# A change to a kernel

A Trainium2 kernel in Tile for eight cores. Each change is traced through the code before it is run; then its result is given, and at the end why.

## The inputs

From the reference program:

~~~python
kernel_name = 'mk_adaln_d1_jaxref_r8_e18a4b'
~~~

The reference program's inputs, by name, type and shape, before any split over the cores:

~~~text
L0_attn_x: bfloat16 [2, 1024, 256]
L0_attn_Wq: bfloat16 [256, 256]
L0_attn_Wk: bfloat16 [256, 256]
L0_attn_Wv: bfloat16 [256, 256]
L0_attn_Wg1: bfloat16 [256, 16]
L0_attn_Wg2: bfloat16 [16, 256]
L0_attn_bg2: bfloat16 [256]
L0_attn_Wgate: bfloat16 [256, 256]
L0_attn_norm_w: bfloat16 [16]
L0_attn_Wo: bfloat16 [256, 256]
L0_ffn_gate_w: bfloat16 [8, 256]
L0_ffn_expert_fc1: bfloat16 [8, 176, 256]
L0_ffn_expert_fc2: bfloat16 [8, 176, 256]
L0_ffn_expert_proj: bfloat16 [8, 256, 176]
L0_ffn_shared_fc1: bfloat16 [704, 256]
L0_ffn_shared_fc2: bfloat16 [704, 256]
L0_ffn_shared_proj: bfloat16 [256, 704]
L0_ffn_shared_gate_w: bfloat16 [1, 256]
L0_c: bfloat16 [2, 256]
L0_wmod: bfloat16 [256, 1536]
~~~

## The kernel

This version passes the check below. Parts that the changes do not touch are left out, as marked.

~~~python
import numpy as np
from concourse import bass, mybir
AF = mybir.ActivationFunctionType
ALU = mybir.AluOpType
AX = mybir.AxisListType
BF = mybir.dt.bfloat16
F32 = mybir.dt.float32
GROUPS = [list(range(8))]
EPS = 1e-5
C_ID = 0
C_U = 128
C_X0 = 256
C_X1 = 264
C_SU = 272
C_S1 = 400
C_BK = 528
C_RP = 656
C_CM = 784
C_ME = 848
C_N = 850
SEL_N = 17 * 128
def _tables():
# ... lines 23 to 49 left out
def input_shard_spec():
    e = ("core_a", "core_b", "hbm")
    return {
        "L0_attn_x": ("core_a", ("core_b", "hbm"), None),
        "L0_c": ("core_a", None),
        "L0_ffn_expert_fc1": (e, None, None),
        "L0_ffn_expert_fc2": (e, None, None),
        "L0_ffn_expert_proj": (e, None, None),
    }
def kernel(tc, ins, outs):
# ... lines 60 to 63 left out
    ctab_d = nc.inline_tensor(ctab.astype(ml_dtypes.bfloat16), name="ctab")
    sel_d = nc.inline_tensor(sel.astype(ml_dtypes.bfloat16), name="seltab")
    V, S, T, G = nc.vector, nc.scalar, nc.tensor, nc.gpsimd
    ET = mybir.EngineType
    with tc.sbuf_pool(name="sb", bufs=1) as sb, tc.psum_pool(name="ps", bufs=6) as pp, \
            tc.psum_pool(name="pso", bufs=1) as po, tc.sbuf_pool(name="wk", bufs=4) as wk, \
            tc.manual_schedule(engines={ET.PE, ET.Activation, ET.DVE, ET.Pool, ET.SP}):
        def ps(shape, name, dt=F32):
            return pp.tile(shape, dt, name=name, tag="ps")
        def sbt(shape, name, dt=BF):
            return sb.tile(shape, dt, name=name)
        mine = [sbt([128, 768], f"mine{i}") for i in range(2)]
        W = [sbt([128, 8, 768], f"W{i}") for i in range(2)]
        st = sbt([128, 66], "st", F32)
        ST = sbt([128, 8, 66], "ST", F32)
        yt = [sbt([128, 256], "y0"), sbt([128, 128], "y1a"), sbt([128, 128], "y1b")]
        YT = [sbt([128, 8, 256], f"Y{t}") for t in range(2)]
        with tc.collective(replica_groups=GROUPS, shared_outs=[W[0][:], W[1][:], ST[:], YT[0][:], YT[1][:]], sems=6) as cc:
            S.preload_act_table_set("natural_log_exp_and_others")
            D = nc.sync
# ... lines 84 to 97 left out
            bg2 = sbt([1, 256], "bg2")
            D.dma_start(out=bg2[:], in_=ins["L0_attn_bg2"][:].unsqueeze(0))
            def wload(key, name):
                t = sbt([128, 2, 256], name)
                D.dma_start(out=t[:], in_=ins[key].rearrange("(k p) n -> p k n", p=128))
                return t
            wk_ = wload("L0_attn_Wk", "wk_")
            fA = sbt([128, 2, 256], "fA")
            fB = sbt([128, 2, 256], "fB")
            pAB = sbt([128, 2, 256], "pAB")
            e1, e2 = ins["L0_ffn_expert_fc1"][0], ins["L0_ffn_expert_fc2"][0]
            D.dma_start(out=fA[:, 0, :], in_=e1[0:128, :])
            D.dma_start(out=fA[:, 1, :], in_=e2[0:128, :])
            D.dma_start(out=pAB[:, :, 0:176], in_=ins["L0_ffn_expert_proj"][0].rearrange("(k p) f -> p k f", p=128))
            wv = wload("L0_attn_Wv", "wv")
            D.dma_start(out=ct[:, 272:C_N], in_=ctab_d[:, 272:C_N])
            D.dma_start(out=wm[:, :, 512:1536], in_=wmd[:, :, 512:1536])
            wq = wload("L0_attn_Wq", "wq")
            wgate = wload("L0_attn_Wgate", "wgate")
            D.dma_start(out=fB[0:48, 0, :], in_=e1[128:176, :])
            D.dma_start(out=fB[0:48, 1, :], in_=e2[128:176, :])
            gw = sbt([9, 256], "gw")
            D.dma_start(out=gw[0:8, :], in_=ins["L0_ffn_gate_w"][:, :])
            D.dma_start(out=gw[8:9, :], in_=ins["L0_ffn_shared_gate_w"][:, :])
            nw = sbt([16, 1], "nw")
            D.dma_start(out=nw[:], in_=ins["L0_attn_norm_w"][:].unsqueeze(1))
            wo = wload("L0_attn_Wo", "wo")
# ... lines 125 to 156 left out
            PD = po.tile([128, 512], F32, name="PD", tag="O0")
            def dummy(n, N=512, to=None):
                to = ps([128, 512], "PE") if to is None else to
                for _ in range(n):
                    T.matmul(to[:, 0:N], dm[:, 0:128], dm[:, 0:N], start=True, stop=True)
            dummy(9, to=PD)
            bs = sbt([128, 2, 6], "bs", F32)
            mv = sbt([128, 2, 2], "mv", F32)
            ce = sbt([128, 2], "ce", F32)
            S.activation(ce[:], cT[:], AF.Exp, scale=-1.0)
            for t in range(2):
                V.bn_stats(out=bs[:, t, :], in_=x[:, t, :])
# ... lines 169 to 185 left out
            G.tensor_copy(out=idf[:], in_=idn)
            def modcol(b0, name):
                m = ps([128, 4], "pm")
                for j in range(4):
                    for k in range(2):
                        T.matmul(m[:, j:j + 1], wm[:, k, b0 + 128 * j:b0 + 128 * j + 128], sT[:, k:k + 1], start=(k == 0), stop=(k == 1))
                o = sbt([128, 4], name, F32)
                V.tensor_copy(out=o[:, 0:2], in_=m[:, 0:2])
                V.tensor_scalar(out=o[:, 2:4], in0=m[:, 2:4], scalar1=1.0, scalar2=None, op0=ALU.add)
                return o
            m1 = modcol(0, "m1")
            wgp = ps([16, 2, 128], "wgp", BF)
            for k in range(2):
                T.transpose(wgp[:, k, :], wg1[:, k, :], idn)
            wg1T = sbt([16, 2, 128], "wg1T")
            S.activation(wg1T[:], wgp[:], AF.Copy, scale=-1.0)
            xT = ps([128, 2, 256], "xT", BF)
            for t in range(2):
                for k in range(2):
                    T.transpose(xT[:, k, t * 128:t * 128 + 128], xn[:, t, k * 128:k * 128 + 128], idn)
            wgf = ps([128, 2, 256], "wgf")
            for k in range(2):
                T.matmul(wgf[:, k, :], wg1T[:, k, :], wg2[:], start=True, stop=True)
            Wg = sbt([128, 2, 256], "Wg")
            nz = [ps([128, 256], f"nz{t}") for t in range(2)]
            for t in range(2):
                T.matmul(nz[t][:], nrow[:], bg2[:], start=True, stop=False)
            dummy(1, to=PD)
            hT = sbt([128, 2, 256], "hT")
            V.tensor_scalar(out=hT[:, 0, :], in0=xT[:, 0, :], scalar1=m1[:, 2:3], scalar2=m1[:, 0:1], op0=ALU.mult, op1=ALU.add)
            S.activation(hT[:, 1, :], xT[:, 1, :], AF.Identity, scale=m1[:, 3:4], bias=m1[:, 1:2])
            V.tensor_copy(out=Wg[:, 0, :], in_=wgf[:, 0, :])
            S.copy(out=Wg[:, 1, :], in_=wgf[:, 1, :])
            for t in range(2):
                for k in range(2):
                    T.matmul(nz[t][:], hT[:, k, t * 128:t * 128 + 128], Wg[:, k, :], start=False, stop=(k == 1))
            uu = sbt([128, 2, 256], "uu", F32)
            sp = sbt([128, 2, 256], "sp")
            for t in range(2):
                V.tensor_scalar(out=uu[:, t, :], in0=nz[t][:], scalar1=40.0, scalar2=None, op0=ALU.min)
            for t in range(2):
                S.activation(uu[:, t, :], uu[:, t, :], AF.Exp)
                S.activation(uu[:, t, :], uu[:, t, :], AF.Ln, bias=1.0)
            kt = ps([128, 2, 256], "kt")
            for t in range(2):
                for k in range(2):
                    T.matmul(kt[:, t, :], hT[:, k, t * 128:t * 128 + 128], wk_[:, k, :], start=(k == 0), stop=(k == 1))
            tA = ps([128, 768], "tA", BF)
            for i in range(2):
                for k in range(2):
                    T.transpose(tA[:, (2 * i + k) * 128:(2 * i + k) * 128 + 128], fA[:, i, k * 128:k * 128 + 128], idn)
            for k in range(2):
                T.transpose(tA[:, 512 + 128 * k:640 + 128 * k], pAB[:, k, 0:128], idn)
            vp = ps([128, 2, 256], "vp")
            for t in range(2):
                for k in range(2):
                    T.matmul(vp[:, t, :], hT[:, k, t * 128:t * 128 + 128], wv[:, k, :], start=(k == 0), stop=(k == 1))
            V.tensor_copy(out=mine[0][:], in_=tA[:])
            for t in range(2):
                V.tensor_tensor(out=sp[:, t, :], in0=uu[:, t, :], in1=nz[t][:], op=ALU.max)
            vt = sbt([128, 2, 256], "vt")
            S.copy(out=vt[:], in_=vp[:])
            ga_s = sbt([128, 2, 256], "ga_s", F32)
            ga_a = sbt([128, 2, 256], "ga_a", F32)
            gax = sbt([128, 2, 256], "gax", F32)
            H = ps([128, 2, 256], "H")
            T.matmul(H[:, 0, :], ct[:, C_SU:C_SU + 128], sp[:, 0, :], start=True, stop=False)
            T.matmul(H[:, 0, :], ct[:, C_S1:C_S1 + 128], sp[:, 1, :], start=False, stop=True)
            T.matmul(H[:, 1, :], ct[:, C_SU:C_SU + 128], sp[:, 1, :], start=True, stop=True)
            Mp = ps([128, 66], "Mp")
            for k in range(2):
# ... lines 257 to 259 left out
            for k in range(2):
                for t in range(2):
                    T.matmul(gt[k][:, t * 128:t * 128 + 128], sp[:, t, k * 128:k * 128 + 128], ct[:, C_U:C_U + 128], start=True, stop=True)
                for t in range(2):
                    cx = C_X0 if t == 0 else C_X1
                    T.matmul(gt[k][:, 256:264], sp[:, t, k * 128:k * 128 + 128], ct[:, cx:cx + 8], start=(t == 0), stop=(t == 1))
            kT = ps([128, 2, 256], "kT")
            for m in range(2):
                for k in range(2):
                    T.matmul(kT[:, m, :], wk_[:, k, m * 128:m * 128 + 128], hT[:, k, :], start=(k == 0), stop=(k == 1))
            eH = sbt([128, 2, 256], "eH", F32)
            Ke = sbt([128, 2, 256], "Ke")
            for t in range(2):
                S.activation(eH[:, t, :], H[:, t, :], AF.Exp)
            for t in range(2):
                V.tensor_tensor(out=Ke[:, t, :], in0=kt[:, t, :], in1=eH[:, t, :], op=ALU.mult)
            S.activation(st[:, 64:66], Mp[:, 64:66], AF.Exp)
            for k in range(2):
                for t in range(2):
                    for r in range(4):
                        c0 = k * 128 + 32 * r
                        T.matmul(Mp[32 * r:32 * r + 32, 32 * k:32 * k + 32], Ke[:, t, c0:c0 + 32], vt[:, t, c0:c0 + 32], start=(t == 0), stop=(t == 1))
            for e in range(2):
                G.tensor_copy(out=Vz[:, e].rearrange("p t (h e v) -> p (t h) e v", e=2, v=16)[:, :, e, :],
                              in_=vt[:].rearrange("p t (h e v) -> p (t h) e v", e=2, v=16)[:, :, e, :])
            eG = sbt([128, 2, 264], "eG", F32)
            eN = sbt([128, 2, 256], "eN", F32)
            Kh = sbt([128, 2, 256], "Kh")
            Qh = sbt([128, 2, 256], "Qh")
            for k in range(2):
                S.activation(eN[:, k, :], gt[k][:, 0:256], AF.Exp, scale=-1.0)
            V.tensor_tensor(out=Kh[:, 0, :], in0=kT[:, 0, :], in1=eN[:, 0, :], op=ALU.mult)
            V.tensor_tensor(out=st[:, 0:64].rearrange("p (k e v) -> p k e v", k=2, e=2), in0=Mp[:, 0:64].rearrange("p (k e v) -> p k e v", k=2, e=2),
                            in1=me[:].unsqueeze(1).unsqueeze(3).to_broadcast([128, 2, 2, 16]), op=ALU.mult)
            incS = cc.remote_dma_broadcast_einops(ST[:], st[:], remote_sem=cc.sems[1], repeat="R p f -> S p R f")
            incA = cc.remote_dma_broadcast_einops(W[0][:], mine[0][:], remote_sem=cc.sems[0], repeat="R p f -> S p R f")
            V.tensor_tensor(out=Kh[:, 1, :], in0=kT[:, 1, :], in1=eN[:, 1, :], op=ALU.mult)
            qT = ps([128, 2, 256], "qT")
            for m in range(2):
                for k in range(2):
                    T.matmul(qT[:, m, :], wq[:, k, m * 128:m * 128 + 128], hT[:, k, :], start=(k == 0), stop=(k == 1))
            for k in range(2):
                S.activation(eG[:, k, :], gt[k][:], AF.Exp)
            kp = ps([128, 2, 256], "kp", BF)
            for k in range(2):
                for t in range(2):
                    T.transpose(kp[:, t, k * 128:k * 128 + 128], Kh[:, k, t * 128:t * 128 + 128], idn)
            for k in range(2):
                V.tensor_tensor(out=Qh[:, k, :], in0=qT[:, k, :], in1=eG[:, k, 0:256], op=ALU.mult)
            Kt = sbt([128, 2, 256], "Kt")
            S.copy(out=Kt[:], in_=kp[:])
            Qe = sbt([128, 2, 2, 256], "Qe")
            V.tensor_scalar(out=Qe[:, 0], in0=Qh[:], scalar1=me[:, 0:1], scalar2=None, op0=ALU.mult)
            V.tensor_scalar(out=Qe[:, 1], in0=Qh[:], scalar1=me[:, 1:2], scalar2=None, op0=ALU.mult)
            fq = sbt([128, 3, 2, 2], "fq", F32)
            G.tensor_tensor(out=fq[:], in0=eG[:, :, 256:259].rearrange("p k c -> p c k").unsqueeze(3).to_broadcast([128, 3, 2, 2]),
                            in1=me[:].unsqueeze(1).unsqueeze(1).to_broadcast([128, 3, 2, 2]), op=ALU.mult)
            gp = ps([128, 2, 256], "gp")
            for m in range(2):
                for k in range(2):
                    T.matmul(gp[:, m, :], wgate[:, k, m * 128:m * 128 + 128], hT[:, k, :], start=(k == 0), stop=(k == 1))
            ge = sbt([128, 2, 256], "ge", F32)
            gl = sbt([128, 2, 256], "gl", F32)
            S.copy(out=gl[:], in_=gp[:])
            S.activation(ge[:], gl[:], AF.Relu, bias=c40[:])
            S.activation(ge[:], ge[:], AF.Exp, scale=-1.0, bias=c40[:])
            tB = ps([128, 768], "tB", BF)
            for i in range(2):
                for k in range(2):
                    T.transpose(tB[:, (2 * i + k) * 128:(2 * i + k) * 128 + 128], fB[:, i, k * 128:k * 128 + 128], idn)
            for k in range(2):
                T.transpose(tB[:, 512 + 128 * k:640 + 128 * k], pAB[:, k, 128:256], idn)
            KV = [ps([128, 2, 2, 32], f"KV{cp}") for cp in range(2)]
            for t in range(2):
                for k in range(2):
                    for cp in range(2):
                        if t + cp == 2:
                            continue
                        P = slice(64 * cp, 64 * cp + 64)
# ... lines 339 to 347 left out
            AT = [ps([128, 2, 2, 2, 64], f"AT{r}") for r in range(4)]
            for t in range(2):
                for cp in range(2):
                    c0 = 128 * t + 64 * cp
                    for k in range(2):
                        for r in range(4):
                            T.matmul(AT[r][64 * cp:64 * cp + 64, t, k, :, :], Kh[32 * r:32 * r + 32, k, c0:c0 + 64],
                                     Qe[32 * r:32 * r + 32, :, k, c0:c0 + 64], start=True, stop=True)
            gab = ps([128, 2, 256], "gab")
            for i, b0 in enumerate((512, 1280)):
                for k in range(2):
                    T.matmul(gab[:, i, :], sTb[:, k, :], wm[:, k, b0:b0 + 256], start=(k == 0), stop=(k == 1))
            Sr = sbt([128, 3, 2, 32], "Sr")
            G.tensor_tensor(out=Sr[:].rearrange("p c k (e v) -> p (c k e) v", v=16), in0=Ts[:].rearrange("p c k (e v) -> p (c k e) v", v=16),
                            in1=fq[:].rearrange("p c k e -> p (c k e)").unsqueeze(2).to_broadcast([128, 12, 16]), op=ALU.mult)
            cm = ct[:, C_CM:C_CM + 64]
            Am = sbt([128, 4, 8, 64], "Am")
            Ae = sbt([128, 2, 8, 64], "Ae")
            cmb = cm.unsqueeze(1).to_broadcast([128, 8, 64])
            for r in (3, 2):
                S.copy(out=Ae[:, r - 2], in_=AT[r][:].rearrange("p t k e l -> p (t k e) l"))
            G.tensor_tensor(out=Am[:, 3], in0=Ae[:, 1], in1=cmb, op=ALU.mult)
            for r in (0, 1):
                V.tensor_tensor(out=Am[:, r], in0=AT[r][:].rearrange("p t k e l -> p (t k e) l"), in1=cmb, op=ALU.mult)
            V.tensor_tensor(out=Am[:, 2], in0=Ae[:, 0], in1=cmb, op=ALU.mult)
            S.copy(out=mine[1][:], in_=tB[:])
            incB = cc.remote_dma_broadcast_einops(W[1][:], mine[1][:], remote_sem=cc.sems[2], repeat="R p f -> S p R f")
            S.activation(ge[:], ge[:], AF.Ln, bias=1.0)
            S.activation(ge[:], ge[:], AF.Exp, scale=-1.0)
            S.activation(ga_a[:], gab[:], AF.Abs, scale=2.0)
            Qg = sbt([128, 2, 256], "Qg")
            for k in range(2):
                G.tensor_tensor(out=Qg[:, k, :].rearrange("p (c t l) -> p c t l", t=2, c=2), in0=Qh[:, k, :].rearrange("p (t c l) -> p c t l", t=2, c=2),
                                in1=eG[:, k, 260:264].rearrange("p (t c) -> p c t", t=2).unsqueeze(3).to_broadcast([128, 2, 2, 64]), op=ALU.mult)
            O = [po.tile([128, 2, 128], F32, name=f"O{t}", tag=f"O{t}") for t in range(2)]
            def av(r):
                for t in range(2):
                    for k in range(2):
                        for e in range(2):
                            for cp in range(2):
                                P = slice(64 * cp, 64 * cp + 64)
                                T.matmul(O[cp][32 * r:32 * r + 32, k, 64 * t:64 * t + 64], Vz[P, e, t, k * 128 + 32 * r:k * 128 + 32 * r + 32],
                                         Am[P, r, t * 4 + k * 2 + e, :], start=(t == 0 and k == 0 and e == 0), stop=False)
# ... lines 391 to 394 left out
            for c in range(1, 4):
                t, cp = c // 2, c % 2
                for k in range(2):
                    for r in range(4):
                        R = slice(32 * r, 32 * r + 32)
                        T.matmul(O[cp][R, k, 64 * t:64 * t + 64], Sr[R, c - 1, k, :], Qh[R, k, 128 * t + 64 * cp:128 * t + 64 * cp + 64], start=False, stop=False)
            wH = sbt([128, 256], "wH")
            wHp = sbt([64, 256], "wHp")
            tHH = ps([128, 2, 256], "tHH", BF)
            tH = tHH[:, 0, :].rearrange("p (a f) -> p a f", f=64)
            for i in range(2):
                for k in range(2):
                    T.transpose(tH[:, 2 * i + k, :], fH[:, i, k * 128:k * 128 + 128], idn[0:64, 0:64])
            for k in range(2):
                T.transpose(tHH[0:64, 1, 128 * k:128 * k + 128], pH[:, k, :], idn)
            nwp = ps([128, 1], "nwp")
            T.matmul(nwp[:], ct[0:16, C_RP:C_RP + 128], nw[:], start=True, stop=True)
            gwp = ps([128, 2, 16], "gwp", BF)
            for k in range(2):
                T.transpose(gwp[:, k, 0:9], gw[:, k * 128:k * 128 + 128], idn[0:9, 0:9])
            m2 = modcol(768, "m2")
            gwT = sbt([128, 2, 9], "gwT", F32)
            V.tensor_copy(out=gwT[:], in_=gwp[:, :, 0:9])
            gwm = sbt([128, 2, 9], "gwm", F32)
            V.tensor_tensor(out=gwm[:], in0=gwT[:], in1=m2[:, 2:4].unsqueeze(2).to_broadcast([128, 2, 9]), op=ALU.mult)
            nwf = sbt([128, 1], "nwf", F32)
            V.tensor_copy(out=nwf[:], in_=nwp[:])
            dummy(2)
            cc.wait_inc(cc.sems[1], incS, acquire=[ST[:]])
            V.tensor_copy(out=Tq[:, 1:4, :], in_=ST[:, bass.ds(base, 3), :])
            for j in (2, 3):
                for k in range(2):
                    V.scalar_tensor_tensor(out=Tq[:, j, 32 * k:32 * k + 32], in0=Tq[:, j - 1, 32 * k:32 * k + 32], scalar=Tq[:, j, 64 + k:65 + k],
                                           in1=Tq[:, j, 32 * k:32 * k + 32], op0=ALU.mult, op1=ALU.add)
            S0b = sbt([128, 2, 32], "S0b")
            V.tensor_copy(out=S0b[:].rearrange("p k f -> p (k f)").unsqueeze(1), in_=Tq[:, bass.ds(quart, 1), 0:64])
            for t in range(2):
                for k in range(2):
                    for r in range(4):
                        R = slice(32 * r, 32 * r + 32)
                        T.matmul(O[t][R, k, :], S0b[R, k, :], Qg[R, k, t * 128:t * 128 + 128], start=False, stop=(k == 1))
            S.copy(out=wH[:], in_=tHH[:, 0, :])
            gs = sbt([128, 2, 256], "gs")
            V.scalar_tensor_tensor(out=gs[:], in0=gl[:], scalar=nwf[:], in1=ge[:], op0=ALU.mult, op1=ALU.mult)
            V.tensor_scalar(out=ga_s[:], in0=gab[:], scalar1=0.0, scalar2=0.5, op0=ALU.is_ge, op1=ALU.subtract)
            V.scalar_tensor_tensor(out=gax[:], in0=ga_a[:], scalar=0.5, in1=ga_s[:], op0=ALU.max, op1=ALU.mult)
            wog = sbt([128, 2, 256], "wog")
            G.tensor_tensor(out=wog[:], in0=wo[:], in1=gax[:, 0:1, :].to_broadcast([128, 2, 256]), op=ALU.mult)
            V.tensor_tensor(out=wHp[:], in0=tHH[0:64, 1, :], in1=gax[0:64, 1, :], op=ALU.mult)
            cc.wait_inc(cc.sems[0], incA, acquire=[W[0][:]])
            cc.wait_inc(cc.sems[2], incB, acquire=[W[1][:]])
            for w in range(2):
                for r0 in (0, 4):
                    G.tensor_tensor(out=W[w][:, r0:r0 + 4, 512:768], in0=W[w][:, r0:r0 + 4, 512:768],
                                    in1=gax[:, 1:2, :].to_broadcast([128, 4, 256]), op=ALU.mult)
            sq = sbt([128, 2, 2, 128], "sq")
            rr = sbt([128, 2, 2, 128], "rr", F32)
# ... lines 452 to 464 left out
            for t in range(2):
                V.tensor_tensor(out=og0[:, t].rearrange("p k (u l) -> p k u l", u=2), in0=O[t][:].rearrange("p k (u l) -> p k u l", u=2),
                                in1=gs[:].rearrange("p k (u c l) -> p c k u l", u=2, c=2)[:, t], op=ALU.mult)
            ssl = []
            for t in range(2):
                ss = ps([128, 2, 128], "ss")
                ssl.append(ss)
                for k in range(2):
                    T.matmul(ss[:, k, :], ct[:, C_BK:C_BK + 128], sq[:, t, k, :], start=True, stop=True)
            for t in range(2):
                S.activation(rr[:, t], ssl[t][:], AF.Ln, bias=eps[:])
# ... lines 476 to 484 left out
            for t in range(2):
                V.tensor_tensor(out=og[:, t], in0=og0[:, t], in1=rb[:, t], op=ALU.mult)
                At = ps([128, 256], "At")
                Atl.append(At)
                for k in range(2):
                    T.matmul(At[:], og[:, t, k, :], wog[:, k, :], start=(k == 0), stop=(k == 1))
            dummy(6)
            b2 = sbt([128, 2, 6], "b2", F32)
            def rstd2(t):
                V.bn_aggr(out=mv2[:, t, :], in_=b2[:, t, :])
                S.activation(rs2[:, t:t + 1], mv2[:, t, 1:2], AF.Ln, bias=eps[:])
                S.activation(rs2[:, t:t + 1], rs2[:, t:t + 1], AF.Exp, scale=-0.5)
            V.tensor_tensor(out=x1[:, 0, :], in0=Atl[0][:], in1=xr[:, 0, :], op=ALU.add)
            V.bn_stats(out=b2[:, 0, :], in_=x1[:, 0, :])
# ... lines 499 to 504 left out
            def post3(t):
                V.tensor_scalar(out=xb[:, t, :], in0=x1[:, t, :], scalar1=mv2[:, t, 0:1], scalar2=rs2[:, t:t + 1], op0=ALU.subtract, op1=ALU.mult)
            def post4(t):
                hp = ps([128, 2, 128], "hp", BF)
                for k in range(2):
                    T.transpose(hp[:, k, :], xb[:, t, k * 128:k * 128 + 128], idn)
                for k in range(2):
                    V.tensor_scalar(out=h2[:, k, t * 128:t * 128 + 128], in0=hp[:, k, :], scalar1=m2[:, 2 + k:3 + k], scalar2=m2[:, k:k + 1], op0=ALU.mult, op1=ALU.add)
            lg = []
            def router_mm():
                l = ps([128, 2, 16], "lg")
                lg.append(l)
                for t in range(2):
                    for k in range(2):
                        T.matmul(l[:, t, 0:9], x1T[:, t, k, :], gwc[:, k, :], start=(k == 0), stop=(k == 1))
            def router_T(t):
                hf = ps([128, 2, 128], "hf")
                for k in range(2):
                    T.transpose(hf[:, k, :], x1[:, t, k * 128:k * 128 + 128], idf[:])
                if t == 0:
                    S.copy(out=x1T[:, t], in_=hf[:])
                else:
                    V.tensor_copy(out=x1T[:, t], in_=hf[:])
            combT = sbt([9, 2, 128], "combT")
            def w2(n, name, dt=F32):
                return sbt([128, 2, n], name, dt)
            l9, m8, dd, th, tsg, den, ex, sm, mk = (w2(n, nm) for n, nm in ((9, "l9"), (8, "m8"), (8, "dd"), (8, "th"), (1, "tsg"), (8, "den"), (8, "ex"), (1, "sm"), (8, "mk")))
            cb = w2(9, "cb", BF)
            def router_a():
                V.tensor_tensor(out=l9[:], in0=lg[0][:, :, 0:9], in1=rs2[:].unsqueeze(2).to_broadcast([128, 2, 9]), op=ALU.mult)
                V.tensor_tensor(out=l9[:], in0=l9[:], in1=krow[:].unsqueeze(1).to_broadcast([128, 2, 9]), op=ALU.add)
                for t in range(2):
                    V.max(out=m8[:, t, :], in_=l9[:, t, 0:8])
                V.tensor_tensor(out=dd[:], in0=l9[:, :, 0:8], in1=m8[:, :, 0:1].to_broadcast([128, 2, 8]), op=ALU.subtract)
                S.activation(th[:], dd[:], AF.Tanh, scale=0.5)
                S.activation(tsg[:], l9[:, :, 8:9], AF.Tanh, scale=0.5)
            def router_b():
                V.tensor_scalar(out=den[:], in0=th[:], scalar1=-1.0, scalar2=1.0, op0=ALU.mult, op1=ALU.add)
                V.reciprocal(out=den[:], in_=den[:])
                V.scalar_tensor_tensor(out=ex[:], in0=th[:], scalar=1.0, in1=den[:], op0=ALU.add, op1=ALU.mult)
                V.tensor_reduce(out=sm[:], in_=ex[:], op=ALU.add, axis=AX.X)
                V.reciprocal(out=sm[:], in_=sm[:])
                V.tensor_tensor(out=mk[:], in0=l9[:, :, 0:8], in1=m8[:, :, 1:2].to_broadcast([128, 2, 8]), op=ALU.is_ge)
                V.tensor_tensor(out=mk[:], in0=mk[:], in1=ex[:], op=ALU.mult)
                V.tensor_tensor(out=cb[:, :, 0:8], in0=mk[:], in1=sm[:].to_broadcast([128, 2, 8]), op=ALU.mult)
                V.tensor_scalar(out=cb[:, :, 8:9], in0=tsg[:], scalar1=0.5, scalar2=0.5, op0=ALU.mult, op1=ALU.add)
            def router_c():
                ctp = ps([9, 2, 128], "ctp", BF)
                for t in range(2):
                    T.transpose(ctp[:, t, :], cb[:, t, :], idn)
                V.tensor_copy(out=combT[:], in_=ctp[:])
            MO = {}
            GR = [(0, 0), (0, 4), (1, 0), (1, 4)]
            def up(t, g, us):
                w, r0 = GR[g]
                hh = [ps([128, 4, 128], f"h{i}") for i in range(2)]
                for i in range(2):
                    for j in range(4):
                        for k in range(2):
                            T.matmul(hh[i][:, j, :], W[w][:, r0 + j, (2 * i + k) * 128:(2 * i + k) * 128 + 128], h2[:, k, t * 128:t * 128 + 128],
                                     start=(k == 0), stop=(k == 1))
                s = wk.tile([128, 4, 128], BF, name="s", tag="s")
                S.activation(s[:], hh[0][:], AF.Silu)
                us.append((s, hh[1]))
            def u_mul(t, g, us):
                s, h = us[g]
                u = sbt([128, 4, 128], f"u{t}{g}")
                V.tensor_tensor(out=u[:], in0=s[:], in1=h[:], op=ALU.mult)
                us[g] = u
            def uph(t, us):
                h1 = ps([64, 2, 128], "h1h")
                for i in range(2):
                    for k in range(2):
                        T.matmul(h1[:, i, :], wH[:, (2 * i + k) * 64:(2 * i + k) * 64 + 64], h2[:, k, t * 128:t * 128 + 128], start=(k == 0), stop=(k == 1))
                s = wk.tile([64, 128], BF, name="sh", tag="sh")
                S.activation(s[:], h1[:, 0, :], AF.Silu)
                u = sbt([64, 128], f"uh{t}")
                V.tensor_tensor(out=u[:], in0=s[:], in1=h1[:, 1, :], op=ALU.mult)
                us.append(u)
            def comb(t, g, us):
                w, r0 = GR[g]
                cp_ = ps([128, 4, 128], "cbp")
                for j in range(4):
                    q = 8 * w + r0 + j
                    T.matmul(cp_[:, j, :], sel_s[:, q * 128:q * 128 + 128], combT[:, t, :], start=True, stop=True)
                cs = wk.tile([128, 4, 128], BF, name="cs", tag="cs")
                S.copy(out=cs[:], in_=cp_[:])
                V.tensor_tensor(out=us[g][:], in0=us[g][:], in1=cs[:], op=ALU.mult)
            def combh(t, us):
                cp_ = ps([64, 128], "cbh")
                T.matmul(cp_[:], sel_s[:, 16 * 128:16 * 128 + 64], combT[:, t, :], start=True, stop=True)
                V.tensor_tensor(out=us[4][:], in0=us[4][:], in1=cp_[:], op=ALU.mult)
            def down(t, g, us, first=False, last=False, cols=slice(0, 256)):
                if first and t not in MO:
                    MO[t] = po.tile([128, 256], F32, name=f"MO{t}", tag=f"O{t}")
                d = slice(512 + cols.start, 512 + cols.stop)
                if g == 4:
                    T.matmul(MO[t][:, cols], us[4][:], wHp[:, cols], start=first, stop=last)
                    return
                w, r0 = GR[g]
                for j in range(4):
                    T.matmul(MO[t][:, cols], us[g][:, j, :], W[w][:, r0 + j, d], start=(first and j == 0), stop=(last and j == 3))
            od = out.rearrange("b t c -> (b t) c").rearrange("(r t u l) c -> t u l r c", t=2, u=2, l=64)
            def store(u, cols):
                for t, eng in ((0, nc.sync), (1, S)):
                    eng.dma_start(out=od[t, u, :, :, cols], in_=YT[u][64 * t:64 * t + 64, :, cols])
            incY = [0, 0]
            def fin(i, t, cols):
                y = yt[i]
                V.tensor_tensor(out=y[:], in0=MO[t][:, cols], in1=x1[:, t, cols], op=ALU.add)
                incY[t] += 0
                iy = cc.remote_dma_broadcast_einops(YT[t][:, :, cols], y[:], remote_sem=cc.sems[3 + i], repeat="R p f -> S p R f")
                return iy
# ... lines 618 to 628 left out
            router_mm()
            u_mul(0, 2, u0)
            router_a()
            up(0, 3, u0)
            u_mul(0, 3, u0)
            uph(0, u0)
            router_b()
            up(1, 0, u1)
            u_mul(1, 0, u1)
            router_c()
            comb(0, 0, u0)
            comb(0, 1, u0)
            up(1, 1, u1)
            u_mul(1, 1, u1)
            comb(0, 2, u0)
            comb(0, 3, u0)
            combh(0, u0)
            up(1, 2, u1)
            u_mul(1, 2, u1)
            down(0, 0, u0, first=True)
            down(0, 1, u0)
            down(0, 2, u0)
            down(0, 3, u0)
            down(0, 4, u0, last=True)
            A = slice(0, 256)
            i0 = fin(0, 0, A)
            up(1, 3, u1)
            u_mul(1, 3, u1)
            comb(1, 0, u1)
            comb(1, 1, u1)
            uph(1, u1)
            comb(1, 2, u1)
            comb(1, 3, u1)
            combh(1, u1)
            cc.wait_inc(cc.sems[3], i0, acquire=[YT[0][:]])
            store(0, slice(0, 256))
            ii = []
            for i, cols in ((1, slice(0, 128)), (2, slice(128, 256))):
                down(1, 0, u1, first=True, cols=cols)
                for g in range(1, 5):
                    down(1, g, u1, last=(g == 4), cols=cols)
                ii.append(fin(i, 1, cols))
            for i, cols in ((0, slice(0, 128)), (1, slice(128, 256))):
                cc.wait_inc(cc.sems[4 + i], ii[i], acquire=[YT[1][:, :, cols]])
                store(1, cols)
~~~

## The check

Each version is built for the chip and then run in the instruction-level simulator with its race detector on. The run must end, and the outputs must be finite and agree with the reference within bounds. A version can fail by a data race, a semaphore race, a deadlock, NaN or inf, wrong values, a read of memory that it has not written, or a refusal by the build. The simulator fills memory that was never written with NaN and refuses most reads of bytes that still belong to an earlier tile. Tile gives a tile its slot at its first write; tiles of one tag take their slots in the order in which the code first writes them, while other ready work may be reordered; a deadlock over slots is found when the kernel is built.

## Change 1, to the kernel above

~~~diff
--- before.py
+++ after.py
@@ -102,6 +102,11 @@
                 D.dma_start(out=t[:], in_=ins[key].rearrange("(k p) n -> p k n", p=128))
                 return t
             wk_ = wload("L0_attn_Wk", "wk_")
+            wv = wload("L0_attn_Wv", "wv")
+            D.dma_start(out=ct[:, 272:C_N], in_=ctab_d[:, 272:C_N])
+            D.dma_start(out=wm[:, :, 512:1536], in_=wmd[:, :, 512:1536])
+            wq = wload("L0_attn_Wq", "wq")
+            wgate = wload("L0_attn_Wgate", "wgate")
             fA = sbt([128, 2, 256], "fA")
             fB = sbt([128, 2, 256], "fB")
             pAB = sbt([128, 2, 256], "pAB")
@@ -109,11 +114,6 @@
             D.dma_start(out=fA[:, 0, :], in_=e1[0:128, :])
             D.dma_start(out=fA[:, 1, :], in_=e2[0:128, :])
             D.dma_start(out=pAB[:, :, 0:176], in_=ins["L0_ffn_expert_proj"][0].rearrange("(k p) f -> p k f", p=128))
-            wv = wload("L0_attn_Wv", "wv")
-            D.dma_start(out=ct[:, 272:C_N], in_=ctab_d[:, 272:C_N])
-            D.dma_start(out=wm[:, :, 512:1536], in_=wmd[:, :, 512:1536])
-            wq = wload("L0_attn_Wq", "wq")
-            wgate = wload("L0_attn_Wgate", "wgate")
             D.dma_start(out=fB[0:48, 0, :], in_=e1[128:176, :])
             D.dma_start(out=fB[0:48, 1, :], in_=e2[128:176, :])
             gw = sbt([9, 256], "gw")
@@ -159,7 +159,7 @@
                 to = ps([128, 512], "PE") if to is None else to
                 for _ in range(n):
                     T.matmul(to[:, 0:N], dm[:, 0:128], dm[:, 0:N], start=True, stop=True)
-            dummy(9, to=PD)
+            dummy(8, to=PD)
             bs = sbt([128, 2, 6], "bs", F32)
             mv = sbt([128, 2, 2], "mv", F32)
             ce = sbt([128, 2], "ce", F32)
@@ -193,20 +193,21 @@
                 V.tensor_copy(out=o[:, 0:2], in_=m[:, 0:2])
                 V.tensor_scalar(out=o[:, 2:4], in0=m[:, 2:4], scalar1=1.0, scalar2=None, op0=ALU.add)
                 return o
-            m1 = modcol(0, "m1")
             wgp = ps([16, 2, 128], "wgp", BF)
             for k in range(2):
                 T.transpose(wgp[:, k, :], wg1[:, k, :], idn)
             wg1T = sbt([16, 2, 128], "wg1T")
             S.activation(wg1T[:], wgp[:], AF.Copy, scale=-1.0)
-            xT = ps([128, 2, 256], "xT", BF)
-            for t in range(2):
-                for k in range(2):
-                    T.transpose(xT[:, k, t * 128:t * 128 + 128], xn[:, t, k * 128:k * 128 + 128], idn)
+            m1 = modcol(0, "m1")
             wgf = ps([128, 2, 256], "wgf")
             for k in range(2):
                 T.matmul(wgf[:, k, :], wg1T[:, k, :], wg2[:], start=True, stop=True)
             Wg = sbt([128, 2, 256], "Wg")
+            S.copy(out=Wg[:], in_=wgf[:])
+            xT = ps([128, 2, 256], "xT", BF)
+            for t in range(2):
+                for k in range(2):
+                    T.transpose(xT[:, k, t * 128:t * 128 + 128], xn[:, t, k * 128:k * 128 + 128], idn)
             nz = [ps([128, 256], f"nz{t}") for t in range(2)]
             for t in range(2):
                 T.matmul(nz[t][:], nrow[:], bg2[:], start=True, stop=False)
@@ -214,8 +215,6 @@
             hT = sbt([128, 2, 256], "hT")
             V.tensor_scalar(out=hT[:, 0, :], in0=xT[:, 0, :], scalar1=m1[:, 2:3], scalar2=m1[:, 0:1], op0=ALU.mult, op1=ALU.add)
             S.activation(hT[:, 1, :], xT[:, 1, :], AF.Identity, scale=m1[:, 3:4], bias=m1[:, 1:2])
-            V.tensor_copy(out=Wg[:, 0, :], in_=wgf[:, 0, :])
-            S.copy(out=Wg[:, 1, :], in_=wgf[:, 1, :])
             for t in range(2):
                 for k in range(2):
                     T.matmul(nz[t][:], hT[:, k, t * 128:t * 128 + 128], Wg[:, k, :], start=False, stop=(k == 1))
@@ -230,24 +229,24 @@
             for t in range(2):
                 for k in range(2):
                     T.matmul(kt[:, t, :], hT[:, k, t * 128:t * 128 + 128], wk_[:, k, :], start=(k == 0), stop=(k == 1))
-            tA = ps([128, 768], "tA", BF)
-            for i in range(2):
-                for k in range(2):
-                    T.transpose(tA[:, (2 * i + k) * 128:(2 * i + k) * 128 + 128], fA[:, i, k * 128:k * 128 + 128], idn)
-            for k in range(2):
-                T.transpose(tA[:, 512 + 128 * k:640 + 128 * k], pAB[:, k, 0:128], idn)
             vp = ps([128, 2, 256], "vp")
             for t in range(2):
                 for k in range(2):
                     T.matmul(vp[:, t, :], hT[:, k, t * 128:t * 128 + 128], wv[:, k, :], start=(k == 0), stop=(k == 1))
-            V.tensor_copy(out=mine[0][:], in_=tA[:])
+            gm0 = ps([128, 256], "gm0")
+            for k in range(2):
+                T.matmul(gm0[:], sTb[:, k, :], wm[:, k, 512:512 + 256], start=(k == 0), stop=(k == 1))
+            dummy(1, to=PD)
             for t in range(2):
                 V.tensor_tensor(out=sp[:, t, :], in0=uu[:, t, :], in1=nz[t][:], op=ALU.max)
+            ga_s = sbt([128, 2, 256], "ga_s", F32)
+            ga_a = sbt([128, 2, 256], "ga_a", F32)
+            gab2 = sbt([128, 2, 256], "gab2", F32)
+            gax = sbt([128, 2, 256], "gax", F32)
+            S.copy(out=gab2[:, 0, :], in_=gm0[:])
+            S.activation(ga_a[:, 0, :], gm0[:], AF.Abs, scale=2.0)
             vt = sbt([128, 2, 256], "vt")
             S.copy(out=vt[:], in_=vp[:])
-            ga_s = sbt([128, 2, 256], "ga_s", F32)
-            ga_a = sbt([128, 2, 256], "ga_a", F32)
-            gax = sbt([128, 2, 256], "gax", F32)
             H = ps([128, 2, 256], "H")
             T.matmul(H[:, 0, :], ct[:, C_SU:C_SU + 128], sp[:, 0, :], start=True, stop=False)
             T.matmul(H[:, 0, :], ct[:, C_S1:C_S1 + 128], sp[:, 1, :], start=False, stop=True)
@@ -267,6 +266,12 @@
             for m in range(2):
                 for k in range(2):
                     T.matmul(kT[:, m, :], wk_[:, k, m * 128:m * 128 + 128], hT[:, k, :], start=(k == 0), stop=(k == 1))
+            tA = ps([128, 768], "tA", BF)
+            for i in range(2):
+                for k in range(2):
+                    T.transpose(tA[:, (2 * i + k) * 128:(2 * i + k) * 128 + 128], fA[:, i, k * 128:k * 128 + 128], idn)
+            for k in range(2):
+                T.transpose(tA[:, 512 + 128 * k:640 + 128 * k], pAB[:, k, 0:128], idn)
             eH = sbt([128, 2, 256], "eH", F32)
             Ke = sbt([128, 2, 256], "Ke")
             for t in range(2):
@@ -279,9 +284,8 @@
                     for r in range(4):
                         c0 = k * 128 + 32 * r
                         T.matmul(Mp[32 * r:32 * r + 32, 32 * k:32 * k + 32], Ke[:, t, c0:c0 + 32], vt[:, t, c0:c0 + 32], start=(t == 0), stop=(t == 1))
-            for e in range(2):
-                G.tensor_copy(out=Vz[:, e].rearrange("p t (h e v) -> p (t h) e v", e=2, v=16)[:, :, e, :],
-                              in_=vt[:].rearrange("p t (h e v) -> p (t h) e v", e=2, v=16)[:, :, e, :])
+            G.tensor_scalar(out=ga_s[:, 0, :], in0=gab2[:, 0, :], scalar1=0.0, scalar2=0.5, op0=ALU.is_ge, op1=ALU.subtract)
+            G.tensor_scalar(out=ga_a[:, 0, :], in0=ga_a[:, 0, :], scalar1=0.5, scalar2=None, op0=ALU.max)
             eG = sbt([128, 2, 264], "eG", F32)
             eN = sbt([128, 2, 256], "eN", F32)
             Kh = sbt([128, 2, 256], "Kh")
@@ -294,35 +298,46 @@
             incS = cc.remote_dma_broadcast_einops(ST[:], st[:], remote_sem=cc.sems[1], repeat="R p f -> S p R f")
             incA = cc.remote_dma_broadcast_einops(W[0][:], mine[0][:], remote_sem=cc.sems[0], repeat="R p f -> S p R f")
             V.tensor_tensor(out=Kh[:, 1, :], in0=kT[:, 1, :], in1=eN[:, 1, :], op=ALU.mult)
+            gp = ps([128, 2, 256], "gp")
+            for m in range(2):
+                for k in range(2):
+                    T.matmul(gp[:, m, :], wgate[:, k, m * 128:m * 128 + 128], hT[:, k, :], start=(k == 0), stop=(k == 1))
             qT = ps([128, 2, 256], "qT")
             for m in range(2):
                 for k in range(2):
                     T.matmul(qT[:, m, :], wq[:, k, m * 128:m * 128 + 128], hT[:, k, :], start=(k == 0), stop=(k == 1))
             for k in range(2):
                 S.activation(eG[:, k, :], gt[k][:], AF.Exp)
+            S.copy(out=mine[0][:], in_=tA[:])
             kp = ps([128, 2, 256], "kp", BF)
             for k in range(2):
                 for t in range(2):
                     T.transpose(kp[:, t, k * 128:k * 128 + 128], Kh[:, k, t * 128:t * 128 + 128], idn)
             for k in range(2):
                 V.tensor_tensor(out=Qh[:, k, :], in0=qT[:, k, :], in1=eG[:, k, 0:256], op=ALU.mult)
+            ge = sbt([128, 2, 256], "ge", F32)
+            gl = sbt([128, 2, 256], "gl", F32)
+            S.copy(out=gl[:], in_=gp[:])
             Kt = sbt([128, 2, 256], "Kt")
             S.copy(out=Kt[:], in_=kp[:])
+            S.activation(ge[:], gl[:], AF.Relu, bias=c40[:])
+            S.activation(ge[:], ge[:], AF.Exp, scale=-1.0, bias=c40[:])
             Qe = sbt([128, 2, 2, 256], "Qe")
             V.tensor_scalar(out=Qe[:, 0], in0=Qh[:], scalar1=me[:, 0:1], scalar2=None, op0=ALU.mult)
             V.tensor_scalar(out=Qe[:, 1], in0=Qh[:], scalar1=me[:, 1:2], scalar2=None, op0=ALU.mult)
             fq = sbt([128, 3, 2, 2], "fq", F32)
             G.tensor_tensor(out=fq[:], in0=eG[:, :, 256:259].rearrange("p k c -> p c k").unsqueeze(3).to_broadcast([128, 3, 2, 2]),
                             in1=me[:].unsqueeze(1).unsqueeze(1).to_broadcast([128, 3, 2, 2]), op=ALU.mult)
-            gp = ps([128, 2, 256], "gp")
-            for m in range(2):
-                for k in range(2):
-                    T.matmul(gp[:, m, :], wgate[:, k, m * 128:m * 128 + 128], hT[:, k, :], start=(k == 0), stop=(k == 1))
-            ge = sbt([128, 2, 256], "ge", F32)
-            gl = sbt([128, 2, 256], "gl", F32)
-            S.copy(out=gl[:], in_=gp[:])
-            S.activation(ge[:], gl[:], AF.Relu, bias=c40[:])
-            S.activation(ge[:], ge[:], AF.Exp, scale=-1.0, bias=c40[:])
+            for e in range(2):
+                G.tensor_copy(out=Vz[:, e].rearrange("p t (h e v) -> p (t h) e v", e=2, v=16)[:, :, e, :],
+                              in_=vt[:].rearrange("p t (h e v) -> p (t h) e v", e=2, v=16)[:, :, e, :])
+            G.tensor_tensor(out=gax[:, 0, :], in0=ga_a[:, 0, :], in1=ga_s[:, 0, :], op=ALU.mult)
+            Qg = sbt([128, 2, 256], "Qg")
+            for k in range(2):
+                G.tensor_tensor(out=Qg[:, k, :].rearrange("p (c t l) -> p c t l", t=2, c=2), in0=Qh[:, k, :].rearrange("p (t c l) -> p c t l", t=2, c=2),
+                                in1=eG[:, k, 260:264].rearrange("p (t c) -> p c t", t=2).unsqueeze(3).to_broadcast([128, 2, 2, 64]), op=ALU.mult)
+            wog = sbt([128, 2, 256], "wog")
+            G.tensor_tensor(out=wog[:], in0=wo[:], in1=gax[:, 0:1, :].to_broadcast([128, 2, 256]), op=ALU.mult)
             tB = ps([128, 768], "tB", BF)
             for i in range(2):
                 for k in range(2):
@@ -353,10 +368,15 @@
                         for r in range(4):
                             T.matmul(AT[r][64 * cp:64 * cp + 64, t, k, :, :], Kh[32 * r:32 * r + 32, k, c0:c0 + 64],
                                      Qe[32 * r:32 * r + 32, :, k, c0:c0 + 64], start=True, stop=True)
-            gab = ps([128, 2, 256], "gab")
-            for i, b0 in enumerate((512, 1280)):
-                for k in range(2):
-                    T.matmul(gab[:, i, :], sTb[:, k, :], wm[:, k, b0:b0 + 256], start=(k == 0), stop=(k == 1))
+            nwp = ps([128, 1], "nwp")
+            T.matmul(nwp[:], ct[0:16, C_RP:C_RP + 128], nw[:], start=True, stop=True)
+            gwp = ps([128, 2, 16], "gwp", BF)
+            for k in range(2):
+                T.transpose(gwp[:, k, 0:9], gw[:, k * 128:k * 128 + 128], idn[0:9, 0:9])
+            gm1 = ps([128, 256], "gm1")
+            for k in range(2):
+                T.matmul(gm1[:], sTb[:, k, :], wm[:, k, 1280:1280 + 256], start=(k == 0), stop=(k == 1))
+            dummy(2)
             Sr = sbt([128, 3, 2, 32], "Sr")
             G.tensor_tensor(out=Sr[:].rearrange("p c k (e v) -> p (c k e) v", v=16), in0=Ts[:].rearrange("p c k (e v) -> p (c k e) v", v=16),
                             in1=fq[:].rearrange("p c k e -> p (c k e)").unsqueeze(2).to_broadcast([128, 12, 16]), op=ALU.mult)
@@ -371,14 +391,11 @@
                 V.tensor_tensor(out=Am[:, r], in0=AT[r][:].rearrange("p t k e l -> p (t k e) l"), in1=cmb, op=ALU.mult)
             V.tensor_tensor(out=Am[:, 2], in0=Ae[:, 0], in1=cmb, op=ALU.mult)
             S.copy(out=mine[1][:], in_=tB[:])
+            S.copy(out=gab2[:, 1, :], in_=gm1[:])
+            S.activation(ga_a[:, 1, :], gm1[:], AF.Abs, scale=2.0)
             incB = cc.remote_dma_broadcast_einops(W[1][:], mine[1][:], remote_sem=cc.sems[2], repeat="R p f -> S p R f")
             S.activation(ge[:], ge[:], AF.Ln, bias=1.0)
             S.activation(ge[:], ge[:], AF.Exp, scale=-1.0)
-            S.activation(ga_a[:], gab[:], AF.Abs, scale=2.0)
-            Qg = sbt([128, 2, 256], "Qg")
-            for k in range(2):
-                G.tensor_tensor(out=Qg[:, k, :].rearrange("p (c t l) -> p c t l", t=2, c=2), in0=Qh[:, k, :].rearrange("p (t c l) -> p c t l", t=2, c=2),
-                                in1=eG[:, k, 260:264].rearrange("p (t c) -> p c t", t=2).unsqueeze(3).to_broadcast([128, 2, 2, 64]), op=ALU.mult)
             O = [po.tile([128, 2, 128], F32, name=f"O{t}", tag=f"O{t}") for t in range(2)]
             def av(r):
                 for t in range(2):
@@ -398,29 +415,9 @@
                     for r in range(4):
                         R = slice(32 * r, 32 * r + 32)
                         T.matmul(O[cp][R, k, 64 * t:64 * t + 64], Sr[R, c - 1, k, :], Qh[R, k, 128 * t + 64 * cp:128 * t + 64 * cp + 64], start=False, stop=False)
-            wH = sbt([128, 256], "wH")
-            wHp = sbt([64, 256], "wHp")
-            tHH = ps([128, 2, 256], "tHH", BF)
-            tH = tHH[:, 0, :].rearrange("p (a f) -> p a f", f=64)
-            for i in range(2):
-                for k in range(2):
-                    T.transpose(tH[:, 2 * i + k, :], fH[:, i, k * 128:k * 128 + 128], idn[0:64, 0:64])
-            for k in range(2):
-                T.transpose(tHH[0:64, 1, 128 * k:128 * k + 128], pH[:, k, :], idn)
-            nwp = ps([128, 1], "nwp")
-            T.matmul(nwp[:], ct[0:16, C_RP:C_RP + 128], nw[:], start=True, stop=True)
-            gwp = ps([128, 2, 16], "gwp", BF)
-            for k in range(2):
-                T.transpose(gwp[:, k, 0:9], gw[:, k * 128:k * 128 + 128], idn[0:9, 0:9])
-            m2 = modcol(768, "m2")
-            gwT = sbt([128, 2, 9], "gwT", F32)
-            V.tensor_copy(out=gwT[:], in_=gwp[:, :, 0:9])
-            gwm = sbt([128, 2, 9], "gwm", F32)
-            V.tensor_tensor(out=gwm[:], in0=gwT[:], in1=m2[:, 2:4].unsqueeze(2).to_broadcast([128, 2, 9]), op=ALU.mult)
+            cc.wait_inc(cc.sems[1], incS, acquire=[ST[:]])
             nwf = sbt([128, 1], "nwf", F32)
             V.tensor_copy(out=nwf[:], in_=nwp[:])
-            dummy(2)
-            cc.wait_inc(cc.sems[1], incS, acquire=[ST[:]])
             V.tensor_copy(out=Tq[:, 1:4, :], in_=ST[:, bass.ds(base, 3), :])
             for j in (2, 3):
                 for k in range(2):
@@ -433,16 +430,13 @@
                     for r in range(4):
                         R = slice(32 * r, 32 * r + 32)
                         T.matmul(O[t][R, k, :], S0b[R, k, :], Qg[R, k, t * 128:t * 128 + 128], start=False, stop=(k == 1))
-            S.copy(out=wH[:], in_=tHH[:, 0, :])
             gs = sbt([128, 2, 256], "gs")
             V.scalar_tensor_tensor(out=gs[:], in0=gl[:], scalar=nwf[:], in1=ge[:], op0=ALU.mult, op1=ALU.mult)
-            V.tensor_scalar(out=ga_s[:], in0=gab[:], scalar1=0.0, scalar2=0.5, op0=ALU.is_ge, op1=ALU.subtract)
-            V.scalar_tensor_tensor(out=gax[:], in0=ga_a[:], scalar=0.5, in1=ga_s[:], op0=ALU.max, op1=ALU.mult)
-            wog = sbt([128, 2, 256], "wog")
-            G.tensor_tensor(out=wog[:], in0=wo[:], in1=gax[:, 0:1, :].to_broadcast([128, 2, 256]), op=ALU.mult)
-            V.tensor_tensor(out=wHp[:], in0=tHH[0:64, 1, :], in1=gax[0:64, 1, :], op=ALU.mult)
             cc.wait_inc(cc.sems[0], incA, acquire=[W[0][:]])
             cc.wait_inc(cc.sems[2], incB, acquire=[W[1][:]])
+            G.tensor_scalar(out=ga_s[:, 1, :], in0=gab2[:, 1, :], scalar1=0.0, scalar2=0.5, op0=ALU.is_ge, op1=ALU.subtract)
+            G.tensor_scalar(out=ga_a[:, 1, :], in0=ga_a[:, 1, :], scalar1=0.5, scalar2=None, op0=ALU.max)
+            G.tensor_tensor(out=gax[:, 1, :], in0=ga_a[:, 1, :], in1=ga_s[:, 1, :], op=ALU.mult)
             for w in range(2):
                 for r0 in (0, 4):
                     G.tensor_tensor(out=W[w][:, r0:r0 + 4, 512:768], in0=W[w][:, r0:r0 + 4, 512:768],
@@ -465,6 +459,11 @@
             for t in range(2):
                 V.tensor_tensor(out=og0[:, t].rearrange("p k (u l) -> p k u l", u=2), in0=O[t][:].rearrange("p k (u l) -> p k u l", u=2),
                                 in1=gs[:].rearrange("p k (u c l) -> p c k u l", u=2, c=2)[:, t], op=ALU.mult)
+            m2 = modcol(768, "m2")
+            gwT = sbt([128, 2, 9], "gwT", F32)
+            V.tensor_copy(out=gwT[:], in_=gwp[:, :, 0:9])
+            gwm = sbt([128, 2, 9], "gwm", F32)
+            V.tensor_tensor(out=gwm[:], in0=gwT[:], in1=m2[:, 2:4].unsqueeze(2).to_broadcast([128, 2, 9]), op=ALU.mult)
             ssl = []
             for t in range(2):
                 ss = ps([128, 2, 128], "ss")
@@ -488,7 +487,17 @@
                 Atl.append(At)
                 for k in range(2):
                     T.matmul(At[:], og[:, t, k, :], wog[:, k, :], start=(k == 0), stop=(k == 1))
-            dummy(6)
+            wH = sbt([128, 256], "wH")
+            wHp = sbt([64, 256], "wHp")
+            tHH = ps([128, 2, 256], "tHH", BF)
+            tH = tHH[:, 0, :].rearrange("p (a f) -> p a f", f=64)
+            for i in range(2):
+                for k in range(2):
+                    T.transpose(tH[:, 2 * i + k, :], fH[:, i, k * 128:k * 128 + 128], idn[0:64, 0:64])
+            for k in range(2):
+                T.transpose(tHH[0:64, 1, 128 * k:128 * k + 128], pH[:, k, :], idn)
+            S.copy(out=wH[:], in_=tHH[:, 0, :])
+            dummy(4)
             b2 = sbt([128, 2, 6], "b2", F32)
             def rstd2(t):
                 V.bn_aggr(out=mv2[:, t, :], in_=b2[:, t, :])
@@ -632,34 +641,35 @@
             up(0, 3, u0)
             u_mul(0, 3, u0)
             uph(0, u0)
+            up(1, 0, u1)
             router_b()
-            up(1, 0, u1)
             u_mul(1, 0, u1)
-            router_c()
-            comb(0, 0, u0)
-            comb(0, 1, u0)
             up(1, 1, u1)
             u_mul(1, 1, u1)
+            up(1, 2, u1)
+            router_c()
+            u_mul(1, 2, u1)
+            V.tensor_tensor(out=wHp[:], in0=tHH[0:64, 1, :], in1=gax[0:64, 1, :], op=ALU.mult)
+            comb(0, 0, u0)
+            up(1, 3, u1)
+            comb(0, 1, u0)
+            u_mul(1, 3, u1)
+            uph(1, u1)
             comb(0, 2, u0)
             comb(0, 3, u0)
             combh(0, u0)
-            up(1, 2, u1)
-            u_mul(1, 2, u1)
             down(0, 0, u0, first=True)
+            comb(1, 0, u1)
             down(0, 1, u0)
+            comb(1, 1, u1)
             down(0, 2, u0)
+            comb(1, 2, u1)
             down(0, 3, u0)
             down(0, 4, u0, last=True)
+            comb(1, 3, u1)
+            combh(1, u1)
             A = slice(0, 256)
             i0 = fin(0, 0, A)
-            up(1, 3, u1)
-            u_mul(1, 3, u1)
-            comb(1, 0, u1)
-            comb(1, 1, u1)
-            uph(1, u1)
-            comb(1, 2, u1)
-            comb(1, 3, u1)
-            combh(1, u1)
             cc.wait_inc(cc.sems[3], i0, acquire=[YT[0][:]])
             store(0, slice(0, 256))
             ii = []
@@ -668,6 +678,6 @@
                 for g in range(1, 5):
                     down(1, g, u1, last=(g == 4), cols=cols)
                 ii.append(fin(i, 1, cols))
-            for i, cols in ((0, slice(0, 128)), (1, slice(128, 256))):
-                cc.wait_inc(cc.sems[4 + i], ii[i], acquire=[YT[1][:, :, cols]])
-                store(1, cols)
+            for i in range(2):
+                cc.wait_inc(cc.sems[4 + i], ii[i], acquire=[YT[1][:]])
+            store(1, slice(0, 256))
~~~

### Trace

1. Hunks in order.
 a. Loads: `wv`, the `ct[:, 272:C_N]` part, the `wm[:, :, 512:1536]` part, `wq` and `wgate` are queued on SP ahead of `fA` and `pAB`.
 b. `dummy(9, to=PD)` becomes `dummy(8, to=PD)`; it touches `PD`, tag O0.
 c. `wgp`/`wg1T` move before `m1`; `xT` moves after `wgf`; the two half copies of `Wg` become one `S.copy`.
 d. `tA` leaves its place after `kt`; `V.tensor_copy(out=mine[0][:], in_=tA[:])` is deleted; `gm0` [128,256] is added with `gab2`, `ga_a[:, 0]` and a `dummy(1, to=PD)`.
 e. `tA` is rebuilt after `kT`.
 f. The `Vz` copies move later on Pool; two Pool `tensor_scalar` calls on `ga_s[:, 0]` and `ga_a[:, 0]` are added.
 g. After `incS`/`incA`: `gp` moves before `qT`; `S.copy(out=mine[0][:], in_=tA[:])` is added; `gl`/`ge` move up; `Qg`, `gax[:, 0]` and `wog` are put on Pool here.
 h. After `AT`: `nwp`, `gwp`, `gm1` and `dummy(2)`; `gab` is gone.
 i. `gab2[:, 1]` and `ga_a[:, 1]` come from `gm1`.
 j. `wH`, `tHH` move after `At`; `m2`, `gwT`, `gwm` move after `og0`; `dummy(6)` becomes 4; half 1 of `gax` goes on Pool after the waits.
 k. The tail is reordered: the `up`, `comb` and `down` calls interleave, `wHp` follows `u_mul(1, 2, u1)`, and a single `store(1, slice(0, 256))` follows both waits.

2. Hunks a and b. `wv`, `wq` and `wgate` get their own tiles through `sbt`, and their readers come much later. `wm` columns 512 to 1535 are written before `gm0` reads 512:768 and `gm1` reads 1280:1536. `fA` and `pAB` are still loaded before the `tA` transposes. One dummy matmul less into `PD` changes no value, since every dummy has `start=True` and nothing printed reads `PD`.

3. Hunk c. Does `wgf` read `wg1T` before it is written? `S.activation(wg1T[:], wgp[:], AF.Copy, scale=-1.0)` precedes it. `S.copy(out=Wg[:], in_=wgf[:])` covers [128,2,256] fp32 = 2 KiB per partition, one whole bank, and ScalarE may read PSUM. Its cast to bf16 lands in SBUF. The `nz` accumulation reads `Wg` afterwards. The hunk holds.

4. Hunk d, operand legality. `gm0` is 1 KiB in one bank, with `start=(k == 0)` for k=0 and accumulation for k=1. `sTb` is made in left-out lines, and the old `gab` loop used it in the same form; whether its write precedes `gm0` is not printed. ScalarE copies `gm0` to `gab2[:, 0, :]` in SBUF, and Pool later reads `gab2`, `ga_a` and `ga_s`. The Trainium skill's PSUM page says GpSimd cannot touch PSUM, and none of these Pool operands is in PSUM. Arithmetic: `ga_a` = |2g|, then max 0.5, times ((g>=0) - 0.5); this is the old `scalar_tensor_tensor` split in two.

5. Hunks d, e and g, the buffer `mine[0]`. Which printed lines write it, and who reads it? Before the change:
 `V.tensor_copy(out=mine[0][:], in_=tA[:])` came after `vp`, well ahead of
 `incA = cc.remote_dma_broadcast_einops(W[0][:], mine[0][:], remote_sem=cc.sems[0], repeat="R p f -> S p R f")`.
 After the change that copy is deleted. The only printed writer is `S.copy(out=mine[0][:], in_=tA[:])`, which stands after `gp`, `qT` and the two `eG` activations. The `incS` and `incA` lines are context lines and did not move; they sit before `Kh[:, 1, :]`, hence before `gp`.
 So the trace order is: `tA` transposes, `Kh[:, 0]`, `st`, `incS`, `incA` (reads all 768 columns of `mine[0]`), `Kh[:, 1]`, `gp`, `qT`, `eG`, then the write of `mine[0]`.

6. Could the dependency tracking turn this round? Dependencies follow the access history in the order the code writes it. When `incA` is traced, `mine[0]` has no earlier printed write, so no read-after-write edge exists; the later `S.copy` is a write after a read and must wait for the send's read. The edge therefore keeps the wrong order instead of repairing it. The pool `sb` has `bufs=1` and each `mine{i}` has its own name, so no second copy of the tile holds older data. A tile gets its slot at its first write, which here follows the read. A write in the left-out lines would have to fill `mine[0]` before this; none is printed, and the deleted copy covered all 128x768 elements.

7. What the read then carries. All eight cores run the same code, so every block of `W[0]` is sent from unwritten `mine[0]`. Pool multiplies `W[0][:, r0:r0 + 4, 512:768]` by `gax`, and `up(t, 0, ...)` and `up(t, 1, ...)` feed those weights to the PE. If the send itself were let through, NaN fill would reach `W[0]`. The read of never-written bytes comes first.

8. PSUM slots, tag ps, six of them. At the first `kT` write the live tiles can be `kt`, `H`, `Mp`, `gt[0]`, `gt[1]`, `kT`; `tA` then waits for `H` or `kt`. `eH` on ScalarE frees `H` and `Ke` on VectorE frees `kt`, and neither needs `tA`. Later `qT` can wait on `Mp` or `kT`, freed by the `st` and `Kh` multiplies. `kp` can wait on `gt`, freed by `eG`, which precedes `S.copy` from `tA`. No cycle there.

9. Hunks h and j. With `tB` and four `AT` live, `nwp` is the sixth, and `gwp` waits for the first `AT` release, done by ScalarE on `AT[3]`, independent of `gwp`. `nwp` is freed at `nwf`, after the `sems[1]` wait; `gwp` at `gwT`, after `m2`. Between them only `gm1`, the dummy and the later tiles need the remaining four slots.

10. Hunks j and k. Does `tHH`, held until `wHp`, starve the tail? Beside it five slots remain. At `up(1, 2, u1)` the live set is `tHH`, two tiles of `up(1, 1)` and two of `up(1, 2)`; `ctp` is the sixth. `router_c` frees `ctp` by VectorE, and `u_mul(1, 1, u1)` stands earlier on that queue. With slots taken from a free pool this advances. `wHp` is written before `down(0, 4, u0, last=True)` reads it, and `wH` before `uph(0, u0)`.

11. Remaining places. `Vz` on Pool precedes `av`. `Qg` and `wog` follow `eG` and `gax[:, 0]` on Pool. `store(1, slice(0, 256))` follows both waits, on `sems[4]` and `sems[5]`, so both column halves of `YT[1]` have arrived before it.

12. Weighing. The only certain fault is that `incA` reads `mine[0]` before its only printed writer, on every schedule and every core. It is met before any NaN reaches an output, and no race arises since the later write is ordered behind the send. Slot pressure in the tail is possible but closes in the counts above. The forecast is a failure by a read of never-written memory.

Verdict before the run: it reads memory that it has not written, or goes out of bounds (chance of passing: 3 in 100).

### Result

The version read memory that it had not written, or went out of bounds.

~~~text
concourse.bass_interp.WorkerFailure: Worker process crashed during simulation: 1 (exit code 1), 4 (exit code 1), 7 (exit code 1)
Worker 1 raised RuntimeError: Attempt to read data for sbuf tensor mine0_108 (id: 6) accessed memory that's uninitialized
(The other workers' errors are in this exception's `raised`, and on stderr.)
~~~

## Trying a fix

Step 5 found this fault. The message's `mine[0]` tensor, `mine0_108` (id: 6), is the source that `incA` reads before `S.copy(out=mine[0][:], in_=tA[:])`. Workers 1, 4 and 7 crashed; the printed error is worker 1's. `mine[1]` is copied before `incB`.

~~~diff
--- before.py
+++ after.py
@@ -297,5 +297,4 @@
                             in1=me[:].unsqueeze(1).unsqueeze(3).to_broadcast([128, 2, 2, 16]), op=ALU.mult)
             incS = cc.remote_dma_broadcast_einops(ST[:], st[:], remote_sem=cc.sems[1], repeat="R p f -> S p R f")
-            incA = cc.remote_dma_broadcast_einops(W[0][:], mine[0][:], remote_sem=cc.sems[0], repeat="R p f -> S p R f")
             V.tensor_tensor(out=Kh[:, 1, :], in0=kT[:, 1, :], in1=eN[:, 1, :], op=ALU.mult)
             gp = ps([128, 2, 256], "gp")
@@ -310,4 +309,5 @@
                 S.activation(eG[:, k, :], gt[k][:], AF.Exp)
             S.copy(out=mine[0][:], in_=tA[:])
+            incA = cc.remote_dma_broadcast_einops(W[0][:], mine[0][:], remote_sem=cc.sems[0], repeat="R p f -> S p R f")
             kp = ps([128, 2, 256], "kp", BF)
             for k in range(2):
~~~

The send now follows the copy of all 768 columns, so it reads written bytes. The sends keep the order `incS`, `incA`, `incB`, and `incA` is still defined before its wait. The copy needs only `tA` and the earlier ScalarE work, none of which needs `incA`, so no cycle is added. The remaining risk is a second fault in the reordered tail or its six PSUM slots, part of which rests on left-out lines. Chance of passing: 83 in 100.

The patched version passed the check.

The pass confirms that the send had only to follow its copy, that the tail holds in the simulator and that its six PSUM slots hold in the build; the patched version was not run on a chip. The patch cures the fault, since `incA` now waits for the filled `mine[0]`. It gives up the send's early place. Moving the copy up, behind the `eH` activations and ahead of `incA`, is another place to mend, which was not run. No run tested the other hunks alone.

## Why change 1 failed

The deciding rule, that most reads of never-written bytes, this send's among them, are refused, comes from the check; that the send does not wait for a writer traced later follows from the code's order. In the original kernel the early `V.tensor_copy(out=mine[0][:], in_=tA[:])` protected the same send.

A chip would be harmed too, though not run: each core would broadcast stale SBUF bytes into `W[0]`, which `up` and `down` use as expert weights.

The trace in hindsight. Step 5 decided it, and steps 6 and 7 drew the right consequence.

Step 10 gives a state that holds only if the PE runs ahead of the readers, in "At `up(1, 2, u1)` the live set is `tHH`, two tiles of `up(1, 1)` and two of `up(1, 2)`": `u_mul(1, 1, u1)` is written before `up(1, 2, u1)`, so both `up(1, 1)` tiles have their last reader written by then. In code order that leaves `tHH` and two `up(1, 2)` tiles, three of six, at the matmuls of `up(1, 2, u1)`.

Step 7 is loose in "feed those weights to the PE": `up` reads columns 0 to 511 of `W[0]`, while columns 512 to 767, which Pool scales, are read by `down`; its conclusion stands. Step 4 left the writer of `sTb` open, on left-out lines. The patched version leaves the tail and `gm0` as the change wrote them and passes, which settles the doubt on slots for the build and the one on `sTb` for the simulator.

To carry over. When a change moves or replaces the writer of a buffer that a remote broadcast sends, check that the send is still written after the new writer, because Tile orders a read only behind writes already traced.
